# A change to a kernel

A Trainium2 kernel in raw Bass. Each change is traced through the code before it is run; then its result is given, and at the end why.

## The inputs

From the reference program:

~~~python
kernel_name = 'mk_gnn_resnorm_d4_gnn_r8_03eb74'
~~~

The reference program's inputs, by name, type and shape:

~~~text
x: float32 [1250, 1024]
src: int32 [21250]
dst: int32 [21250]
edge_type_8: int32 [21250]
L0_gnn_W: float32 [1024, 1024]
L0_gnn_b: float32 [1024]
L1_gnn_W_self0: float32 [1024, 1024]
L1_gnn_W_neigh0: float32 [1024, 1024]
L1_gnn_b0: float32 [1024]
L1_gnn_W_self1: float32 [1024, 1024]
L1_gnn_W_neigh1: float32 [1024, 1024]
L1_gnn_b1: float32 [1024]
L2_gnn_rms_w: float32 [1024]
L2_gnn_W_down: float32 [1024, 256]
L2_gnn_Wl: float32 [256, 256]
L2_gnn_Wr: float32 [256, 256]
L2_gnn_att: float32 [4, 64]
L2_gnn_W_up: float32 [256, 1024]
L3_gnn_weight: float32 [8, 1024, 1024]
L3_gnn_root: float32 [1024, 1024]
L3_gnn_bias: float32 [1024]
L3_gnn_w_gate: float32 [2048, 1024]
L3_gnn_b_gate: float32 [1024]
~~~

## The kernel

This version passes the check below. Parts that the changes do not touch are left out, as marked.

~~~python
from contextlib import ExitStack
import concourse.bass as bass
from concourse import mybir
F32 = mybir.dt.float32
F32R = mybir.dt.float32r
F16 = mybir.dt.float16
I32 = mybir.dt.int32
ALU = mybir.AluOpType
ACT = mybir.ActivationFunctionType
AX = mybir.AxisListType
N = 1250
D = 1024
NT = 10
EP = 125
ET = 170
NREL = 8
ROWS = [128] * 9 + [98]
HW = [640, 610]
HC = [[(0, 384), (384, 256)], [(0, 384), (384, 226)]]
CH = [(0, 418), (418, 416), (834, 416)]
# ... lines 21 to 25 left out
XS = 1024.0
# ... lines 27 to 32 left out
class Queue:
# ... lines 34 to 36 left out
    def wait(self, tok):
        sem, v = tok
        if v > self.seen.get(sem, 0):
            self.seen[sem] = v
            self.items.append(lambda e: e.wait_ge(sem.h, v))
    def put(self, fn, deps, sem, k):
        last = {}
        for s, v in deps:
            last[s] = max(v, last.get(s, 0))
        for t in last.items():
            self.wait(t)
        if sem is None:
            self.items.append(fn)
            return None
        sem.n += k
        self.items.append(lambda e: fn(e).then_inc(sem.h, k))
        return (sem, sem.n)
# ... lines 54 to 60 stand in the diff
        def sem(name):
# ... lines 62 to 69 stand in the diff
        X1 = dram("X1", (N, D))
        X2 = dram("X2", (N, D))
# ... lines 72 to 77 stand in the diff
        P, V, A, G = sem("P"), sem("V"), sem("A"), sem("G")
        dmas = []
        def dsem(name):
            s = sem(name)
            dmas.append(s)
            return s
        def pe(fn, *deps):
            return PE.put(fn, deps, P, 1)
        def dv(fn, *deps, chain=True):
            if chain:
                DV.wait((V, V.n))
            return DV.put(fn, deps, V, 1)
        def ac(fn, *deps):
            return AC.put(fn, deps, A, 1)
        def pl(fn, *deps):
            return PL.put(fn, deps, G, 1)
        def dma(q, s, o, i, *deps, scattered=False):
            return q.put(lambda e: e.dma_start(o, i, allow_slow_non_contiguous=scattered), deps, s, 16)
        def barrier(also=()):
            for q in (PE, DV, AC, SP):
                for s in (P, V, A, *bar_dmas, *also):
                    q.wait((s, s.n))
        banks = [ctx.enter_context(nc.psum_tensor(f"ps{i}", [128, 512], F32)) for i in range(8)]
        free = [[] for _ in range(8)]
        turn = [0]
        def bank(n=8):
            b = turn[0] % n
            turn[0] += 1
            return b, banks[b]
        def mm(b, ap, pairs, *deps):
            for t in (*free[b], *deps):
                PE.wait(t)
            n = len(pairs)
            for q, (l, r) in enumerate(pairs):
                f = (lambda e, l=l, r=r, q=q: e.matmul(ap, l, r, start=(q == 0), stop=(q == n - 1)))
                tok = PE.put(f, (), P if q == n - 1 else None, 1)
            return tok
        ident = at("ident", [128, 128], F32, 0)
# ... lines 116 to 130 left out
        rw = at("rw", [128, 8], F32, 17.625)
        brel = at("brel", [128, 8], F32, 17.65625)
        bg = at("bg", [128, 8], F32, 17.6875)
# ... lines 134 to 139 left out
        mvb = at("mvb", [128, NT, 2], F32, 18.28125)
        rsd = at("rsd", [128, NT], F32, 18.375)
        vpe = at("vpe", [128, NT], F32, 18.4375)
        nmr = at("nmr", [128, NT], F32, 18.5)
        stb = at("stb", [128, NT, 4, 6], F32, 18.5625)
        O = 19.5
# ... lines 146 to 161 left out
        s_e = dsem("s_e")
        for n, a in enumerate((src, dst, ety)):
            t_e = dma(SP, s_e, ei[:, n, :], a.rearrange("(p t) -> p t", t=ET))
        s_z0 = [dsem(f"s_z0{i}") for i in range(3)]
# ... lines 166 to 168 left out
        s_w0 = dsem("s_w0")
        wt = at("wt", [128, 8, D], F32, O + 40)
# ... lines 171 to 173 left out
        s_bc = dsem("s_bc")
        t_b = dma(SP, s_bc, bc[:, :], b0.rearrange("(a n) -> a n", a=1).broadcast_to([128, D]))
        s_z1 = dsem("s_z1")
# ... lines 177 to 189 left out
        def dedupe(w, t0, n):
            for g in range(t0, t0 + n, 4):
                ts = list(range(g, min(g + 4, t0 + n)))
                b, ps = bank()
                for t in free[b]:
                    PE.wait(t)
# ... lines 196 to 228 left out
        s_t0 = [dsem(f"s_t0{i}") for i in range(3)]
# ... lines 230 to 234 left out
        bar_dmas = []
        yraw = at("yraw", [128, NT, D], F32, O)
        t_ones = dv(lambda e: e.memset(mvb[:, :, :], 1.0), chain=False)
        more = (None for q in range(5) for _ in dedupe(1, 34 * q, 34))
# ... lines 239 to 249 left out
        for _ in more:
# ... lines 251 to 253 left out
        s_sl = [dsem(f"s_sl{i}") for i in range(5)]
# ... lines 255 to 274 left out
        s_bd = dsem("s_bd")
        for k in range(NT):
            t_bd = dma(SP, s_bd, BD[128 * k:128 * k + ROWS[k], :], bp[0:ROWS[k], k, :].bitcast(F32), t_bp)
        pv = psd[:, 0:20].rearrange("p (i c) -> p i c", c=2)
        dv(lambda e: e.tensor_copy(deg[:, 0:9], pv[:, 0:9, 0]), t_d)
        free[bd] = [dv(lambda e: e.tensor_copy(deg[0:98, 9:10], pv[0:98, 9:10, 0]))]
        def rsqrt(y, v, t, deps=()):
# ... lines 282 to 287 left out
        def stats(i, j, v, deps):
            return dv(lambda e: e.bn_stats(stb[0:ROWS[i], i, j, :], v), *deps, chain=False)
        def aggregate(i, n):
            r = ROWS[i]
            return dv(lambda e: e.bn_aggr(mvb[0:r, i, :], stb[0:r, i, 0:n, :].rearrange("p a b -> p (a b)")))
        def rstd(i0, i1):
            dv(lambda e: e.tensor_scalar(out=vpe[:, i0:i1], in0=mvb[:, i0:i1, 1], scalar1=LN_EPS, scalar2=None, op0=ALU.add))
            rsqrt(rsd[:, i0:i1], vpe[:, i0:i1], nmr[:, i0:i1])
            return dv(lambda e: e.scalar_tensor_tensor(out=nmr[:, i0:i1], in0=mvb[:, i0:i1, 0], scalar=-1.0,
                                                       in1=rsd[:, i0:i1], op0=ALU.mult, op1=ALU.mult))
# ... lines 298 to 311 left out
        xT = at("xT", [128, 8, N], F32, O)
        xtl = at("xtl", [128, 8, N], F32R, O)
        xth = at("xth", [128, 8, N], F32R, O + 39.25)
        am = at("am", [128, NT, N], F32R, O + 78.5)
        zt = [at(f"zt{i}", [128, D], F32, kb) for i, kb in enumerate((3, 11.75, O + 128, O + 132))]
        s_xr = [dsem(f"s_xr{i}") for i in range(4)]
        s_xo = [dsem(f"s_xo{i}") for i in range(4)]
        def transpose_rows(i, tile, deps, split):
            r = ROWS[i]
            for h in range(2):
                b, ps = bank()
                for t in (*free[b], *deps):
                    PE.wait(t)
                for m in range(4):
                    k = 4 * h + m
                    f = (lambda e, k=k, m=m, ps=ps: e.transpose(
                        ps[:, 128 * m:128 * m + r], tile[0:r, 128 * k:128 * k + 128], ident[0:r, 0:r]))
                    tok = PE.put(f, (), P if m == 3 else None, 1)
                pv = ps[:, :].rearrange("p (m c) -> p m c", m=4)[:, :, 0:r]
                s = (slice(None), slice(4 * h, 4 * h + 4), slice(128 * i, 128 * i + r))
                if split:
                    t = ac(lambda e, pv=pv, s=s: e.activation(xth[s], pv, ACT.Copy), tok)
                    free[b] = [dv(lambda e, pv=pv, s=s: e.tensor_tensor(xtl[s], pv, xth[s].bitcast(F32), ALU.subtract),
                                  t, chain=False)]
                else:
                    free[b] = [ac(lambda e, pv=pv, s=s: e.activation(xT[s], pv, ACT.Copy), tok)]
            return tok
        def turn_counts(d):
            r = ROWS[d]
            for g in range(3):
                b, ps = bank()
                ks = list(range(4 * g, min(4 * g + 4, NT)))
                for t in free[b]:
                    PE.wait(t)
# ... lines 346 to 410 left out
        s_wp = [dsem(f"s_wp{i}") for i in range(2)]
        s_ho = [dsem(f"s_ho{i}") for i in range(5)]
        s_tx = [dsem(f"s_tx{i}") for i in range(5)]
        wp_used = [[t_bp_read[9], t_bd], [t_bp_read[9], t_bd]]
        wb_used = [[t_bp_read[5], t_bd], [t_bp_read[7], t_bd]]
# ... lines 416 to 465 left out
        for q in (DV, AC, SP):
            for t in (*stores, t_bd):
                q.wait(t)
        t_b = load_bias(bb0, t_x1)
        t_z1 = fill_counts(2)
        s_tr = dsem("s_tr")
# ... lines 472 to 474 left out
        s_em = dsem("s_em")
# ... lines 476 to 503 left out
        s_lt = [dsem(f"s_lt{i}") for i in range(NL)]
# ... lines 505 to 518 left out
        zl = [at(f"zl{i}", [128, D], F32, kb) for i, kb in enumerate(
            (11.75, O + 147.5, O + 151.5, O + 155.5, O + 159.5, O + 179.5, O + 183.5))]
        NZ = len(zl)
        s_zl = [dsem(f"s_zl{i}") for i in range(NZ)]
        s_x2 = [dsem(f"s_x2{i}") for i in range(NZ)]
        t_zl, t_x2, z_rows = {}, {}, {}
# ... lines 525 to 555 left out
        def norm_x2(i, t):
            r, a = ROWS[i], i % NZ
            t_x2[i] = ac(lambda e: e.activation(zl[a][0:r, :], zl[a][0:r, :], ACT.Identity, scale=rsd[0:r, i:i + 1],
                                                bias=nmr[0:r, i:i + 1]), t_rs[i], *t)
            t_st[i] = dma(AC, s_x2[a], X2[128 * i:128 * i + r, :], zl[a][0:r, :], t_x2[i])
# ... lines 561 to 573 stand in the diff
        dma(SP, s_wd, rw[:, :], rmsw.rearrange("(k p) -> p k", p=128), scattered=True)
        dma(SP, s_wd, wd[:, :, :], wdown.rearrange("(k p) n -> p k n", p=128), t_l1)
        dma(SP, s_wd, wlr[:, 0, :, :], wl.rearrange("(k p) n -> p k n", p=128))
        dma(SP, s_wd, wlr[:, 1, :, :], wr.rearrange("(k p) n -> p k n", p=128))
        t_wd = dma(SP, s_wd, atb[:, :],
                   att.rearrange("h d -> (h d)").rearrange("(a n) -> a n", a=1).broadcast_to([128, 256]), t_l1)
        dv(lambda e: e.tensor_tensor(t10[:, :], rsd[:, :], rsd[:, :], ALU.mult))
# ... lines 581 to 590 stand in the diff
                t = dma(SP, s_zl[a], zl[a][0:r, :], ZD[128 * n:128 * n + r, :], t_p, t_st[i], *z_rows[n])
# ... lines 592 to 602 stand in the diff
        t_kept = [t_st[i] for i in range(NT)]
        t_on = dv(lambda e: e.memset(xlx[:, :, :, 64:65], 1.0), t_p, *t_kept)
        s_xl = dsem("s_xl")
        for i in range(NT):
# ... lines 607 to 614 left out
            t0 = dv(lambda e, i=i, r=r, ps=ps: e.tensor_scalar(
# ... lines 616 to 629 left out
        for i0, i1, r in ((0, 9, 128), (9, 10, 98)):
            t_ed = diag_logits(dv, zg, zh, ed, atb, xlx, xrn, i0, i1, r, t_wd)
        s_ed = dsem("s_ed")
        diag = EM.rearrange("a (b h) -> (a b) h", h=4)
        for i in range(NT):
# ... lines 635 to 644 stand in the diff
        used = [[], []]
        LAG = 8
        def put_logits(t):
            PL.put(lambda e: e.indirect_dma_start(
# ... lines 649 to 654 stand in the diff
                tok = PL.put(lambda e, buf=buf, tab=tab, row=row, a=a, m=m, t=t: e.indirect_dma_start(
                    out=buf[a][:, m, :], out_offset=None, in_=tab,
                    in_offset=bass.IndirectOffsetOnAxis(ap=ei[:, row, t:t + 1], axis=0)),
                    (t_xl, *used[a]), s_g[a], 16)
            if m == NB - 1:
                last = logits(gl[a][:, :, :], gr[a][:, :, :],
                              ee[:, t - NB + 1:t + 1, :].rearrange("p m h -> p (m h)"), NB,
                              gl[a][:, :, :], gr[a][:, :, :], tok)
# ... lines 663 to 674 stand in the diff
        NPT = 11
        pt = [at(f"pt{i}", [128, 4, 128], F32, O + 128 + 2 * i) for i in range(NPT)]
        gn = at("gn", [128, NT, 256], F32, O + 160.25)
        gT = at("gT", [128, 2, N], F32, O + 170.25)
        wu = at("wu", [128, 2, D], F32, O + 180.25)
# ... lines 680 to 686 stand in the diff
        pturn = [0]
        parts_of, t_sum, t_gn = {}, {}, {}
# ... lines 689 to 694 left out
        s_nb = [dsem(f"s_nb{i}") for i in range(2)]
# ... lines 696 to 710 left out
        def turn_over(i, h):
            r, s = ROWS[i], (4 * i + h) % 6
            parts_of[i, h] = []
            for g in range(3):
                ks = list(range(4 * g, min(4 * g + 4, NT)))
                b, ps = bank(6)
                for t in (*free[b], t_exp[i, h]):
                    PE.wait(t)
# ... lines 719 to 724 left out
                for kk, rk in ([(ks, 128)] if g < 2 else [(ks[0:1], 128), (ks[1:2], 98)]):
                    m0 = kk[0] - ks[0]
                    pv = ps[0:rk, :].rearrange("p (m c) -> p m c", m=4)[:, m0:m0 + len(kk), 0:r]
# ... lines 728 to 743 left out
        def normalise(i):
            r, a, b = ROWS[i], i % 2, 6 + i % 2
            pv = banks[b][0:r, 0:260].rearrange("p (h c) -> p h c", h=4)
# ... lines 747 to 753 left out
        def turn_back(i):
            r = ROWS[i]
            b, ps = bank(6)
            for t in (*free[b], t_gn[i]):
                PE.wait(t)
            for k in range(2):
                f = (lambda e, k=k: e.transpose(
                    ps[:, 128 * k:128 * k + r], gn[0:r, i, 128 * k:128 * k + 128], ident[0:r, 0:r]))
                tok = PE.put(f, (), P if k == 1 else None, 1)
            free[b] = [ac(lambda e: e.activation(
# ... lines 764 to 769 stand in the diff
        exponentials(0, 1)
        heads = [(i, h) for i in range(NT) for h in range(4)]
        for g, (i, h) in enumerate(heads):
# ... lines 773 to 792 left out
        s_2l = dsem("s_2l")
        t_2l = [dma(SP, s_2l, z3[i][0:ROWS[i], :], X2[128 * i:128 * i + ROWS[i], :], *eb_used[0],
                    *(eb_used[1] if i > 3 else ())) for i in range(NT)][-1]
        bar_dmas = [*s_eb, s_wd]
        barrier()
        mh = at("mh", [128, 8, 640], F32R, O)
        ml = at("ml", [128, 8, 640], F32R, O + 20)
        xh = at("xh", [128, NT, D], F16, O + 40)
        xo = at("xo", [128, NT, D], F16, O + 60)
        a16 = [at(f"a16{i}", [128, NT, 640], F16, O + 80 + 12.5 * i) for i in range(2)]
# ... lines 803 to 851 stand in the diff
                b, ps = bank()
                c = slice(512 * j, 512 * j + 512)
                tok = mm(b, ps[0:r, :], [(gT[:, k, 128 * i:128 * i + r], wu[:, k, c]) for k in range(2)], t_gT, t_wu)
# ... lines 855 to 859 left out
            if i in (4, 9):
                t_rs = rstd(i - 4, i + 1)
                for q in range(i - 4, i + 1):
                    r = ROWS[q]
                    t1 = ac(lambda e, r=r, q=q: e.activation(z3[q][0:r, :], z3[q][0:r, :], ACT.Identity,
                                                             scale=rsd[0:r, q:q + 1], bias=nmr[0:r, q:q + 1]), t_rs)
                    t1 = ac(lambda e, r=r, q=q: e.mul(xh[0:r, q, :], z3[q][0:r, :], XS), t1)
# ... lines 867 to 872 stand in the diff
            t = dv(lambda e: e.tensor_tensor(ml[:, f, o0:o0 + cn], src_ap, mh[:, f, o0:o0 + cn].bitcast(F32),
                                             ALU.subtract), t, chain=False)
# ... lines 875 to 899 stand in the diff
            w_lo(n)
        def add_scaled(rel):
            def evac(o, c, c0, o0, cn, b, ps, tok):
                q = tmp_n[0] % 3
# ... lines 904 to 914 stand in the diff
                                                in_=a16[n % 2][:, :, 0:HW[halves[n][0]]].rearrange("p k d -> p d k"),
                                                axis=AX.X, op=ALU.add), t)
        t_as = total_counts(0, t_cnt)
        for n, (h, rel) in enumerate(halves):
            av = a16[n % 2]
# ... lines 920 to 933 left out
            for o in weigh(h, add_scaled(rel)):
                if n + 1 < len(halves):
                    if o < 5:
                        load_counts(n + 1, 2 * o)
# ... lines 938 to 948 stand in the diff
                for q, x in enumerate((xh, xo)):
                    PE.items.append(lambda e, m=m, i=i, r=r, q=q, x=x: e.matmul(
                        ps[:, 128 * m:128 * m + r], x[0:r, i, 128 * o:128 * o + 128], ident16[0:r, 0:r],
# ... lines 952 to 975 stand in the diff
                bx, px = bank()
                for t in free[bx]:
# ... lines 978 to 984 stand in the diff
                    op1=ALU.add), t, tx, chain=False)
                t3 = dv(lambda e: e.tensor_tensor(zz[q][:, 0:cn], zz[q][:, 0:cn], tmp[q][:, 0:cn], ALU.mult), t1, t2)
# ... lines 987 to 1029 stand in the diff
        @block.sync
        def _(e):
            SP.run(e)
        @block.tensor
        def _(e):
            PE.run(e)
        @block.vector
        def _(e):
            DV.run(e)
        @block.scalar
        def _(e):
            AC.run(e)
        @block.gpsimd
        def _(e):
            PL.run(e)
def diag_logits(dv, zg, zh, ed, atb, xlx, xrn, i0, i1, r, dep):
    for i in range(i0, i1):
        dv(lambda e, i=i: e.tensor_tensor(zg[0:r, i, :].rearrange("p (h d) -> p h d", h=4), xlx[0:r, i, :, 0:64],
                                          xrn[0:r, i, :].rearrange("p (h d) -> p h d", h=4), ALU.add), dep)
        dv(lambda e, i=i: e.scalar_tensor_tensor(out=zh[0:r, i, :], in0=zg[0:r, i, :], scalar=0.2, in1=zg[0:r, i, :],
                                                 op0=ALU.mult, op1=ALU.max))
        dv(lambda e, i=i: e.tensor_tensor(zg[0:r, i, :], zh[0:r, i, :], atb[0:r, :], ALU.mult))
        t = dv(lambda e, i=i: e.tensor_reduce(out=ed[0:r, i, :], in_=zg[0:r, i, :].rearrange("p (h d) -> p h d", h=4),
                                              axis=AX.X, op=ALU.add))
# ... lines 1054 to 1060 stand in the diff
    import concourse.bacc as bacc
    from concourse.bass_utils import run_bass_kernel_spmd
# ... lines 1063 to 1070 stand in the diff
            a = a[0] if len(a) == 1 else a
        a = np.ascontiguousarray(a)
        arrays[f"in_{name}"] = a
        args.append(nc.dram_tensor(f"in_{name}", a.shape, mybir.dt.from_np(a.dtype), kind="ExternalInput").ap())
    args.append(nc.dram_tensor("out_0", (N, D), F32, kind="ExternalOutput").ap())
# ... lines 1076 to 1078 left out
~~~

## The check

Each version is built for the chip and then run in the instruction-level simulator with its race detector on. The run must end, and the outputs must be finite and agree with the reference within bounds. A version can fail by a data race, a semaphore race, a deadlock, NaN or inf, wrong values, a read of memory that it has not written, or a refusal by the build. The simulator fills memory that was never written with NaN and refuses most reads of bytes that still belong to an earlier tile. The race detector takes semaphore waits and drains, with what follows from them, as order. Queue order serves between TensorE's matmuls and transposes, except in the row-tile case below; on another engine it does not order a compute instruction's write after an earlier compute instruction's read, whatever the distance. It also counts as data races, when nothing orders them, two engines on one PSUM bank and 32-partition quadrant, reads included; two matmuls from different row tiles of one tiling mode into one bank and quadrant; and two Pool instructions in which different Q7 cores both read or both write the same 16 partitions, the cores being counted from each operand's start partition. A wait on an engine's compute instruction covers its earlier compute instructions. Most reads of SBUF or PSUM bytes last written under another tensor's name are refused, padding included.

## Change 1, to the kernel above

~~~diff
--- before.py
+++ after.py
@@ -54,7 +54,7 @@
     def run(self, e):
         for f in self.items:
             f(e)
-def program(nc, x, xt, src, dst, ety, w0, b0, ws0, wn0, bb0, ws1, wn1, bb1, rmsw, wdown, wl, wr, att, wup,
+def program(nc, x, xt, src, dst, ety, w0, b0, ws0, wn0, bb0, ws1, wn1, bb1, rmsw, wdown, wl, wr, att, wup, wupt,
             wrel, root, bias, wgate, bgate, out):
     ctx = ExitStack()
     with ctx:
@@ -62,8 +62,8 @@
             return Sem(ctx.enter_context(nc.semaphore(name)))
         def at(name, shape, dt, kb):
             return nc.alloc_sbuf_tensor_at(name, shape, dt, offset=BASE + int(kb * KB))
-        def dram(name, shape):
-            return nc.dram_tensor(name, shape, F32, kind="Internal").ap()
+        def dram(name, shape, dt=F32):
+            return nc.dram_tensor(name, shape, dt, kind="Internal").ap()
         T0 = [dram(f"T0_{i}", (TPAD, N)) for i in range(3)]
         TR = dram("TR", (RPAD, N))
         EM = dram("EM", (TPAD, N * 4))
@@ -72,6 +72,9 @@
         HD = dram("HD", (N, D))
         ZD = dram("ZD", (N, D))
         BD = dram("BD", (N, N))
+        XW = dram("XW", (2, 8, 128, N))
+        WW = dram("WW", (2, 8, 128, 2, 2, 128))
+        GD = dram("GD", (2, 128, 2, 2, 640))
         XL = dram("XL", (N, 256))
         XR = dram("XR", (N, 256))
         PE, DV, AC, PL, SP = Queue(), Queue(), Queue(), Queue(), Queue()
@@ -561,13 +564,14 @@
         t_rs, t_st = {}, {}
         wd = at("wd", [128, 8, 256], F32, O + 127.5)
         wlr = at("wlr", [128, 2, 2, 256], F32, O + 135.5)
-        xd = at("xd", [128, 2, N], F32, O + 40)
+        xd = at("xd", [128, 2, N], F32, O + 94.5)
+        wds = at("wds", [128, 2, 8, 256], F32R, O + 78.5)
         xlx = at("xlx", [128, NT, 4, 65], F32, O + 150)
         xrn = at("xrn", [128, NT, 256], F32, O + 160.25)
         atb = at("atb", [128, 256], F32, O + 171)
-        zg = at("zg", [128, NT, 256], F32, O)
-        zh = at("zh", [128, NT, 256], F32, O + 10)
-        ed = at("ed", [128, NT, 4], F32, O + 20)
+        zg = at("zg", [128, NT, 256], F32, O + 104.5)
+        zh = at("zh", [128, NT, 256], F32, O + 114.5)
+        ed = at("ed", [128, NT, 4], F32, O + 187.5)
         s_wd = dsem("s_wd")
         sage(ws1, wn1, first, turn_h, finish_outer)
         t_l1 = (P, P.n)
@@ -581,10 +585,11 @@
         dv(lambda e: e.tensor_tensor(t10[:, :], t10[:, :], mvb[:, :, 1], ALU.mult))
         dv(lambda e: e.tensor_scalar(out=vpe[:, :], in0=t10[:, :], scalar1=RMS_EPS, scalar2=None, op0=ALU.add))
         t_rms = rsqrt(rms[:, :], vpe[:, :], t10[:, :])
-        t_wd2 = dv(lambda e: e.tensor_tensor(wd[:, :, :], wd[:, :, :], rw[:, :, None].broadcast_to([128, 8, 256]), ALU.mult),
-                   t_wd)
+        t = dv(lambda e: e.tensor_tensor(wd[:, :, :], wd[:, :, :], rw[:, :, None].broadcast_to([128, 8, 256]), ALU.mult), t_wd)
+        t = ac(lambda e: e.activation(wds[:, 0, :, :], wd[:, :, :], ACT.Copy), t)
+        t_wd2 = dv(lambda e: e.tensor_tensor(wds[:, 1, :, :], wd[:, :, :], wds[:, 0, :, :].bitcast(F32), ALU.subtract), t)
         for i in range(NT):
-            t_p = transpose_rows(i, zl[i % NZ], [t_x2[i]], False)
+            t_p = transpose_rows(i, zl[i % NZ], [t_x2[i]], True)
             n = i + NZ
             if n < NT:
                 r, a = ROWS[n], n % NZ
@@ -592,11 +597,13 @@
                 norm_x2(n, (t,))
             if i in (3, 6, 9):
                 c0, cn = CH[i // 3 - 1]
-                t_xt = (A, A.n)
+                t_xt = (V, V.n)
                 for o in range(2):
                     b, ps = bank()
-                    tok = mm(b, ps[:, 0:cn], [(wd[:, k, 128 * o:128 * o + 128], xT[:, k, c0:c0 + cn]) for k in range(8)],
-                             t_wd2, t_xt)
+                    oo = slice(128 * o, 128 * o + 128)
+                    tok = mm(b, ps[:, 0:cn], [p for k in range(8) for p in (
+                        (wds[:, 0, k, oo], xth[:, k, c0:c0 + cn]), (wds[:, 0, k, oo], xtl[:, k, c0:c0 + cn]),
+                        (wds[:, 1, k, oo], xth[:, k, c0:c0 + cn]))], t_wd2, t_xt)
                     free[b] = [ac(lambda e, o=o, c0=c0, cn=cn, ps=ps: e.activation(
                         xd[:, o, c0:c0 + cn], ps[:, 0:cn], ACT.Copy), tok)]
         t_xd = (A, A.n)
@@ -635,10 +642,103 @@
             r = ROWS[i]
             a0 = 128 * i * (N + 1)
             t_dg = dma(AC, s_ed, diag[a0:a0 + (r - 1) * (N + 1) + 1:N + 1, :], ed[0:r, i, :], t_ed, t_em)
+        def weights(tiles, raw, parts, sems, raw_used, parts_used):
+            t_raw, t_hi, t_w = {}, {}, {}
+            def load(n):
+                if n < len(tiles):
+                    t_raw[n] = dma(SP, sems[n % 3], raw[n % 3][:, :, :], tiles[n], *raw_used[n % 3])
+            def hi(n):
+                if n < len(tiles):
+                    t_hi[n] = ac(lambda e: e.activation(parts[n % 3][:, 0, :, :], raw[n % 3][:, :, :], ACT.Copy),
+                                 t_raw[n], *parts_used[n % 3])
+            def lo(n):
+                if n < len(tiles):
+                    t_w[n] = dv(lambda e: e.tensor_tensor(parts[n % 3][:, 1, :, :], raw[n % 3][:, :, :],
+                                                          parts[n % 3][:, 0, :, :].bitcast(F32), ALU.subtract),
+                                t_hi[n], chain=False)
+                    raw_used[n % 3] = [t_w[n]]
+            return load, hi, lo, t_w
+        wraw2 = [at(f"wraw2{i}", [128, 8, 128], F32, O + 172.25 + 4 * i) for i in range(3)]
+        whl2 = [at(f"whl2{i}", [128, 2, 8, 128], F32R, O + 78.5 + 8 * i) for i in range(3)]
+        wut = at("wut", [128, 8, 256], F32, O + 104.5)
+        wus = at("wus", [128, 2, 8, 256], F32R, O + 112.5)
+        ones = at("ones", [128, 128], F32, 0.5)
+        wmean = at("wmean", [128, 256], F32, 15.75)
+        xw_t = [at(f"xw_t{i}", [128, 418], F32, 1 + 1.65625 * i) for i in range(3)]
+        wa_t = at("wa_t", [128, 256], F32, 6)
+        wb_t = [at(f"wb_t{i}", [128, 2, 2, 128], F32R, 11.75 + 2 * i) for i in range(2)]
+        s_xw = [dsem(f"s_xw{i}") for i in range(3)]
+        s_ww = [dsem(f"s_ww{i}") for i in range(2)]
+        s_w2 = [dsem(f"s_w2{i}") for i in range(3)]
+        s_wut = dsem("s_wut")
+        dv(lambda e: e.memset(ones[:, :], 1.0))
+        t_early = [t_ed, (P, P.n), *t_kept]
+        tiles2 = [w[o] for w in (root, wgate[1]) for o in range(8)]
+        whl_used2 = [list(t_early) for _ in range(3)]
+        load2, hi2, lo2, t_w2 = weights(tiles2, wraw2, whl2, s_w2, [t_early] * 3, whl_used2)
+        tt_done = [(s, s.n) for s in (*s_ho, *s_tx)] + t_kept
+        t_wut = dma(SP, s_wut, wut[:, :, :], wupt, *t_early)
+        def meanwhile():
+            b, ps = bank()
+            tok = mm(b, ps[:, 0:256], [(ones[:, :], wut[:, k, :]) for k in range(8)], t_wut, (V, V.n))
+            free[b] = [dv(lambda e, ps=ps: e.tensor_scalar(out=wmean[:, :], in0=ps[:, 0:256], scalar1=1.0 / D, scalar2=None,
+                                                           op0=ALU.mult), tok, *tt_done, chain=False)]
+            t = dv(lambda e: e.tensor_tensor(wut[:, :, :], wut[:, :, :], wmean[:, None, :].broadcast_to([128, 8, 256]),
+                                             ALU.subtract))
+            t = ac(lambda e: e.activation(wus[:, 0, :, :], wut[:, :, :], ACT.Copy), t)
+            t_wus = dv(lambda e: e.tensor_tensor(wus[:, 1, :, :], wut[:, :, :], wus[:, 0, :, :].bitcast(F32), ALU.subtract), t)
+            for n in range(3):
+                load2(n)
+            for n in range(2):
+                hi2(n)
+                lo2(n)
+            xw_used = [tt_done] * 3
+            wa_used = list(tt_done)
+            wb_used = [tt_done] * 2
+            m = 0
+            yield
+            for n in range(16):
+                hi2(n + 2)
+                load2(n + 3)
+                w = whl2[n % 3]
+                b, ps = bank()
+                tok = mm(b, ps[:, 0:256], [p for k in range(8) for p in (
+                    (w[:, 0, k, :], wus[:, 0, k, :]), (w[:, 0, k, :], wus[:, 1, k, :]), (w[:, 1, k, :], wus[:, 0, k, :]))],
+                    t_w2[n], t_wus)
+                free[b] = [ac(lambda e, ps=ps: e.activation(wa_t[:, :], ps[:, 0:256], ACT.Copy), tok, *wa_used)]
+                t_wa = free[b][0]
+                for c0, cn in CH:
+                    a = m % 3
+                    m += 1
+                    b, ps = bank()
+                    tok = mm(b, ps[:, 0:cn], [p for k in range(8) for p in (
+                        (w[:, 0, k, :], xth[:, k, c0:c0 + cn]), (w[:, 0, k, :], xtl[:, k, c0:c0 + cn]),
+                        (w[:, 1, k, :], xth[:, k, c0:c0 + cn]))])
+                    free[b] = [ac(lambda e, ps=ps, a=a, cn=cn: e.activation(xw_t[a][:, 0:cn], ps[:, 0:cn], ACT.Copy),
+                                  tok, *xw_used[a])]
+                    xw_used[a] = [dma(AC, s_xw[a], XW[n // 8, n % 8, :, c0:c0 + cn], xw_t[a][:, 0:cn], free[b][0])]
+                b, ps = bank()
+                for t in (*free[b], t_wa):
+                    PE.wait(t)
+                for g in range(2):
+                    f = (lambda e, g=g, ps=ps: e.transpose(
+                        ps[:, 128 * g:128 * g + 128], wa_t[:, 128 * g:128 * g + 128], ident[:, :]))
+                    tok = PE.put(f, (), P if g else None, 1)
+                wa_used = [tok]
+                whl_used2[n % 3][:] = [tok]
+                a = n % 2
+                pv = ps[:, 0:256].rearrange("p (g c) -> p g c", g=2)
+                t = ac(lambda e, pv=pv, a=a: e.activation(wb_t[a][:, 0, :, :], pv, ACT.Copy), tok, *wb_used[a])
+                t = dv(lambda e, pv=pv, a=a: e.tensor_tensor(wb_t[a][:, 1, :, :], pv, wb_t[a][:, 0, :, :].bitcast(F32),
+                                                             ALU.subtract), t, *wb_used[a], chain=False)
+                free[b] = [t]
+                wb_used[a] = [dma(AC, s_ww[a], WW[n // 8, n % 8], wb_t[a][:, :, :, :].bitcast(F32), t)]
+                lo2(n + 2)
+                yield
         NB = 5
-        gl = [at(f"gl{i}", [EP, NB, 256], F32, O + 40 + 5 * i) for i in range(2)]
-        gr = [at(f"gr{i}", [EP, NB, 256], F32, O + 50 + 5 * i) for i in range(2)]
-        ee = at("ee", [EP, ET, 4], F32, O + 60)
+        gl = [at(f"gl{i}", [EP, NB, 256], F32, O + 129 + 5 * i) for i in range(2)]
+        gr = [at(f"gr{i}", [EP, NB, 256], F32, O + 139 + 5 * i) for i in range(2)]
+        ee = at("ee", [EP, ET, 4], F32, O + 184.5)
         s_g = [dsem(f"s_g{i}") for i in range(2)]
         s_sc = dsem("s_sc")
         t_ee = {}
@@ -649,6 +749,8 @@
                 out=diag, out_offset=bass.IndirectOffsetOnAxis(ap=adr[:, 0, t:t + 1], axis=0),
                 in_=ee[:, t, :], in_offset=None, bounds_check=TPAD * N - 1, oob_is_err=True),
                 (t_ee[t], t_dg, (s_sc, s_sc.n)), s_sc, 16)
+        other = meanwhile()
+        next(other)
         for t in range(ET):
             a, m = (t // NB) % 2, t % NB
             for buf, tab, row in ((gl, XL, 0), (gr, XR, 1)):
@@ -663,12 +765,13 @@
                 used[a] = [last]
                 for q in range(t - NB + 1, t + 1):
                     t_ee[q] = last
+                next(other, None)
             if t >= LAG:
                 put_logits(t - LAG)
         for t in range(ET - LAG, ET):
             put_logits(t)
         t_sc = (s_sc, s_sc.n)
-        bar_dmas = [s_wd, s_xl, s_ed, *s_g]
+        bar_dmas = [s_wd, s_xl, s_ed, *s_g, *s_xw, *s_ww]
         barrier()
         eb = [at(f"eb{i}", [128, N, 4], F32, O + 19.75 * i) for i in range(2)]
         pb = [at(f"pb{i}", [128, N], F32, O + 40 + 4.90625 * i) for i in range(6)]
@@ -680,7 +783,6 @@
         mx = at("mx", [128, 2, 4], F32, O + 69.5)
         rd = at("rd", [128, 2, 4], F32, O + 69.5625)
         s_eb = [dsem(f"s_eb{i}") for i in range(2)]
-        t_wu = dma(SP, s_wd, wu[:, :, :], wup.rearrange("(k p) n -> p k n", p=128))
         t_exp, t_eb, eb_used, t_max = {}, {}, [[], []], {}
         pt_used = [[] for _ in range(NPT)]
         pb_used = [[] for _ in range(6)]
@@ -764,6 +866,7 @@
                 gT[:, :, 128 * i:128 * i + r], ps[:, 0:256].rearrange("p (k c) -> p k c", k=2)[:, :, 0:r], ACT.Copy), tok)]
         load_logits(0)
         load_logits(1)
+        t_wu = dma(SP, s_wd, wu[:, :, :], wup.rearrange("(k p) n -> p k n", p=128), t_sc)
         for h in range(4):
             maxima(0, h)
         exponentials(0, 0)
@@ -803,49 +906,43 @@
         acc = at("acc", [128, 8, N], F32, O + 121)
         wraw = [at(f"wraw{i}", [128, 8, 128], F32, O + 160.25 + 4 * i) for i in range(3)]
         whl = [at(f"whl{i}", [128, 2, 8, 128], F32R, O + (105, 113, 172.25)[i]) for i in range(3)]
-        ar = [at(f"ar{i}", [128, 640], F32, 1 + 2.5 * i) for i in range(4)]
-        asum = at("asum", [128, 640], F32, O + 180.25)
-        ib = at("ib", [128, 640], F32, O + 182.75)
-        tmp = [at(f"tmp{i}", [128, 384], F32, 11 + 1.5 * i) for i in range(3)]
-        s_ar = [dsem(f"s_ar{i}") for i in range(4)]
+        NA = 3
+        ar = [at(f"ar{i}", [128, 640], F32, 1 + 2.5 * i) for i in range(NA)]
+        tmp = [at(f"tmp{i}", [128, 384], F32, 8.5 + 1.5 * i) for i in range(3)]
+        asum = at("asum", [128, 640], F32, 13)
+        ib = at("ib", [128, 640], F32, O + 180.25)
+        rsb = at("rsb", [128, N], F32, O + 182.75)
+        gs = at("gs", [128, 2, 2, 640], F32R, O + 92.5)
+        ws = [at(f"ws{i}", [128, 2, 2, 128], F32R, kb) for i, kb in enumerate((O + 102.5, 15.5, O + 168.25))]
+        s_ws = [dsem(f"s_ws{i}") for i in range(3)]
+        s_gd = dsem("s_gd")
+        s_g2 = dsem("s_g2")
+        s_acc = dsem("s_acc")
+        s_ar = [dsem(f"s_ar{i}") for i in range(NA)]
         s_wq = [dsem(f"s_wq{i}") for i in range(3)]
         s_br = dsem("s_br")
         dma(SP, s_br, brel[:, :], bias.rearrange("(k p) -> p k", p=128), scattered=True)
         t_br = dma(SP, s_br, bg[:, :], bgate.rearrange("(k p) -> p k", p=128), scattered=True)
-        ar_used = [[] for _ in range(4)]
+        ar_used = [[] for _ in range(NA)]
         a_free = [[], []]
-        t_pad = [dv(lambda e, a=a: e.memset(a16[a][:, 9, :], 0.0), chain=False) for a in range(2)][-1]
+        t_pad = [dv(lambda e: e.memset(a16[0][:, 9, :], 0.0), chain=False)]
         halves = [(h, rel) for rel in range(NREL) for h in range(2)]
         def load_counts(n, k):
-            (h, rel), q, rk = halves[n], (NT * n + k) % 4, ROWS[k]
+            (h, rel), q, rk = halves[n], (NT * n + k) % NA, ROWS[k]
             w = HW[h]
             t0 = dma(SP, s_ar[q], ar[q][0:rk, 0:w], TR[rel * N + 128 * k:rel * N + 128 * k + rk, 640 * h:640 * h + w],
                      t_tr, *ar_used[q])
-            t = ac(lambda e: e.activation(a16[n % 2][0:rk, k, 0:w], ar[q][0:rk, 0:w], ACT.Copy), t0, t_pad, *a_free[n % 2])
+            t = ac(lambda e: e.activation(a16[n % 2][0:rk, k, 0:w], ar[q][0:rk, 0:w], ACT.Copy), t0, t_pad[n % 2],
+                   *a_free[n % 2])
             ar_used[q] = [t]
             return t
-        wlist = [wrel[rel, o] for h, rel in halves for o in range(8)]
-        wlist += [w[o] for _ in range(2) for w in (root, wgate[1], wgate[0]) for o in range(8)]
-        t_raw, t_hi, t_w = {}, {}, {}
+        wlist = [wrel[rel, o] for h, rel in halves for o in range(8)] + [wgate[0][o] for _ in range(2) for o in range(8)]
         raw_used = [[], [], []]
         whl_used = [[], [], []]
-        def w_load(n):
-            if n < len(wlist):
-                t_raw[n] = dma(SP, s_wq[n % 3], wraw[n % 3][:, :, :], wlist[n], *raw_used[n % 3])
-        def w_hi(n):
-            if n < len(wlist):
-                t_hi[n] = ac(lambda e: e.activation(whl[n % 3][:, 0, :, :], wraw[n % 3][:, :, :], ACT.Copy),
-                             t_raw[n], *whl_used[n % 3])
-        def w_lo(n):
-            if n < len(wlist):
-                t_w[n] = dv(lambda e: e.tensor_tensor(whl[n % 3][:, 1, :, :], wraw[n % 3][:, :, :],
-                                                      whl[n % 3][:, 0, :, :].bitcast(F32), ALU.subtract),
-                            t_hi[n], chain=False)
-                raw_used[n % 3] = [t_w[n]]
+        w_load, w_hi, w_lo, t_w = weights(wlist, wraw, whl, s_wq, raw_used, whl_used)
+        t_acc0 = dma(SP, s_acc, acc[:, :, :], XW[0].rearrange("o p n -> p o n"))
         for n in range(2):
             w_load(n)
-        ones = at("ones", [128, 128], F32, 0.5)
-        dv(lambda e: e.memset(ones[:, :], 1.0))
         for i in range(NT):
             r = ROWS[i]
             for j in range(2):
@@ -867,6 +964,54 @@
                     t_x3 = dv(lambda e, r=r, q=q: e.scalar_tensor_tensor(
                         out=xo[0:r, q, :], in0=z3[q][0:r, :], scalar=XS, in1=xh[0:r, q, :], op0=ALU.mult,
                         op1=ALU.subtract), t1, chain=False)
+        t_last = (P, P.n)
+        for g in range(3):
+            ks = list(range(4 * g, min(4 * g + 4, NT)))
+            b, ps = bank()
+            for m, i in enumerate(ks):
+                r = ROWS[i]
+                tok = mm(b, ps[:, 128 * m:128 * m + r], [(rsd[0:r, i:i + 1].broadcast_to([r, 128]), ident[0:r, 0:r])], t_rs)
+            w = sum(ROWS[i] for i in ks)
+            free[b] = [ac(lambda e, ps=ps, g=g, w=w: e.activation(rsb[:, 512 * g:512 * g + w], ps[:, 0:w], ACT.Copy), tok)]
+        t_rsb = free[b][0]
+        t_gs = dv(lambda e: e.tensor_tensor(gT[:, :, :], gT[:, :, :], rsb[:, None, :].broadcast_to([128, 2, N]), ALU.mult),
+                  t_rsb, chain=False)
+        t_xs = [pl(lambda e, o=o: e.tensor_tensor(acc[:, o, :], acc[:, o, :], rsb[:, :], ALU.mult), t_acc0, t_rsb)
+                for o in range(8)]
+        ws_n = [0]
+        ws_used = [[], [], [t_last]]
+        def load_ws(p, o):
+            n = ws_n[0] % 3
+            ws_n[0] += 1
+            return n, dma(PL, s_ws[n], ws[n][:, :, :, :], WW[p, o], *ws_used[n])
+        def up(n, o0, cn):
+            return [p for k in range(2) for p in ((ws[n][:, 0, k, :], gs[:, 0, k, o0:o0 + cn]),
+                                                  (ws[n][:, 0, k, :], gs[:, 1, k, o0:o0 + cn]),
+                                                  (ws[n][:, 1, k, :], gs[:, 0, k, o0:o0 + cn]))]
+        t_gd = ()
+        wsq = [load_ws(0, 0), load_ws(0, 1)]
+        for h in range(2):
+            hs = slice(640 * h, 640 * h + HW[h])
+            t = ac(lambda e, hs=hs, h=h: e.activation(gs[:, 0, :, 0:HW[h]], gT[:, :, hs], ACT.Copy), t_gs, (P, P.n), *t_gd)
+            t = dv(lambda e, hs=hs, h=h: e.tensor_tensor(gs[:, 1, :, 0:HW[h]], gT[:, :, hs],
+                                                         gs[:, 0, :, 0:HW[h]].bitcast(F32), ALU.subtract),
+                   t, (P, P.n), *t_gd, chain=False)
+            t_gd = (dma(SP, s_gd, GD[h, :, :, :, 0:HW[h]], gs[:, :, :, 0:HW[h]].bitcast(F32), t),)
+            for o in range(8):
+                n, t_ws = wsq.pop(0)
+                if 8 * h + o + 2 < 16:
+                    wsq.append(load_ws(0, (o + 2) % 8))
+                for o0, cn in HC[h]:
+                    b, ps = bank()
+                    tok = mm(b, ps[:, 0:cn], up(n, o0, cn), t_ws, t)
+                    av = acc[:, o, 640 * h + o0:640 * h + o0 + cn]
+                    free[b] = [dv(lambda e, ps=ps, o=o, cn=cn, av=av: e.scalar_tensor_tensor(
+                        out=av, in0=ps[:, 0:cn], scalar=brel[:, o:o + 1], in1=av, op0=ALU.add, op1=ALU.add),
+                        tok, t_xs[o], t_br, chain=False)]
+                ws_used[n] = [tok]
+        t_init = (P, P.n)
+        a_free[1] = [*t_gd, t_init]
+        t_pad.append(dv(lambda e: e.memset(a16[1][:, 9, :], 0.0), *a_free[1], chain=False))
         t_m = [[], []]
         def split_m(f, c, o0, cn, src_ap, *deps):
             t = ac(lambda e: e.activation(mh[:, f, o0:o0 + cn], src_ap, ACT.Copy), *deps)
@@ -875,25 +1020,27 @@
             t_m[c] = [t]
             return t
         step = [0]
-        def weigh(h, evac, *deps):
+        def weigh(h, evac, more=None, ready=None):
             for o in range(8):
                 n = step[0]
                 step[0] += 1
                 w_hi(n + 2)
-                w_load(n + 3) if n + 3 not in t_raw else None
+                w_load(n + 3)
                 hi, lo = whl[n % 3][:, 0], whl[n % 3][:, 1]
                 for c, (o0, cn) in enumerate(HC[h]):
                     b, ps = bank()
                     tok = mm(b, ps[:, 0:cn], [p for k in range(8) for p in (
                         (hi[:, k, :], mh[:, k, o0:o0 + cn]), (hi[:, k, :], ml[:, k, o0:o0 + cn]),
-                        (lo[:, k, :], mh[:, k, o0:o0 + cn]))], t_w[n], *t_m[c])
+                        (lo[:, k, :], mh[:, k, o0:o0 + cn]))] + (more(o, o0, cn) if more else []), t_w[n], *t_m[c],
+                        *(ready(o) if ready else ()))
                     evac(o, c, 640 * h + o0, o0, cn, b, ps, tok)
                 whl_used[n % 3] = [tok]
                 w_lo(n + 2)
                 yield o
         tmp_n = [0]
         t_acc = {}
-        raw_used[2] = [t_x3]
+        raw_used[2] = [t_gs, t_init]
+        whl_used[2] = [t_gs, *t_gd]
         w_load(2)
         for n in range(2):
             w_hi(n)
@@ -904,11 +1051,7 @@
                 tmp_n[0] += 1
                 t = dv(lambda e: e.tensor_tensor(tmp[q][:, 0:cn], ps[:, 0:cn], ib[:, o0:o0 + cn], ALU.mult), tok, chain=False)
                 free[b] = [t]
-                if rel == 0:
-                    dv(lambda e: e.tensor_scalar(out=acc[:, o, c0:c0 + cn], in0=tmp[q][:, 0:cn], scalar1=brel[:, o:o + 1],
-                                                 scalar2=None, op0=ALU.add), t, t_br, t_x3)
-                else:
-                    dv(lambda e: e.tensor_tensor(acc[:, o, c0:c0 + cn], tmp[q][:, 0:cn], acc[:, o, c0:c0 + cn], ALU.add), t)
+                dv(lambda e: e.tensor_tensor(acc[:, o, c0:c0 + cn], tmp[q][:, 0:cn], acc[:, o, c0:c0 + cn], ALU.add), t)
             return evac
         def total_counts(n, t):
             return dv(lambda e: e.tensor_reduce(out=asum[:, 0:HW[halves[n][0]]],
@@ -938,11 +1081,27 @@
                         t_cnt = load_counts(n + 1, 2 * o + 1)
                     if o == 6:
                         t_as = total_counts(n + 1, t_cnt)
-        zx = at("zx", [128, 8, 640], F32, O + 80)
-        zz = [at(f"zz{i}", [128, 384], F32, 1 + 1.5 * i) for i in range(3)]
-        on = [at(f"on{i}", [128, D], F32, O + 80 + 4 * i) for i in range(5)]
-        s_out = dsem("s_out")
-        t_out = ()
+        on = [at(f"on{i}", [128, D], F32, O + 80 + 4 * i) for i in range(3)]
+        on_end = [at(f"on_end{i}", [128, D], F32, O + 4 * i) for i in range(5)]
+        zz = [at(f"zz{i}", [128, 384], F32, 13 + 1.5 * i) for i in range(3)]
+        xs = [at(f"xs{i}", [128, 640], F32, 1 + 2.5 * i) for i in range(3)]
+        ws = [at(f"wt{i}", [128, 2, 2, 128], F32R, O + (102.5, 180.25)[i]) for i in range(2)]
+        s_xs = [dsem(f"s_xs{i}") for i in range(3)]
+        s_out = [dsem(f"s_out{i}") for i in range(8)]
+        ws_used = [[(P, P.n), (V, V.n)] for _ in range(2)]
+        xs_used = [[(A, A.n)] for _ in range(3)]
+        gs_used = [(P, P.n)]
+        on_used = [[] for _ in range(3)]
+        gate_n = [0]
+        t_xw = {}
+        def gate_load(h, o):
+            n = gate_n[0]
+            gate_n[0] += 1
+            q, a, w = n % 2, n % 3, HW[h]
+            t0 = dma(PL, s_ws[q], ws[q][:, :, :, :], WW[1, o], *ws_used[q])
+            t1 = dma(SP, s_xs[a], xs[a][:, 0:w], XW[1, o, :, 640 * h:640 * h + w], *xs_used[a])
+            t_xw[h, o] = q, a, t0, pl(lambda e: e.tensor_tensor(xs[a][:, 0:w], xs[a][:, 0:w], rsb[:, 640 * h:640 * h + w],
+                                                               ALU.mult), t1)
         def x_turned(o, tiles, ps):
             for m, i in enumerate(tiles):
                 r = ROWS[i]
@@ -952,24 +1111,14 @@
                         start=(q == 0), stop=(q == 1))) if (m, q) != (len(tiles) - 1, 1) else None
             return PE.put(lambda e: e.matmul(ps[:, 128 * m:128 * m + r], x[0:r, i, 128 * o:128 * o + 128],
                                              ident16[0:r, 0:r], start=False, stop=True), (), P, 1)
+        prior = ()
         for h in range(2):
             tiles = [[5 * h, 5 * h + 1, 5 * h + 2], [5 * h + 3, 5 * h + 4]]
-            for f in range(8):
-                for c, (o0, cn) in enumerate(HC[h]):
-                    b, ps = bank()
-                    for t in free[b]:
-                        PE.wait(t)
-                    tok = x_turned(f, tiles[c], ps)
-                    free[b] = [split_m(f, c, o0, cn, ps[:, 0:cn], tok)]
-            def add_root(o, c, c0, o0, cn, b, ps, tok):
-                free[b] = [dv(lambda e: e.scalar_tensor_tensor(
-                    out=acc[:, o, c0:c0 + cn], in0=ps[:, 0:cn], scalar=1.0 / XS, in1=acc[:, o, c0:c0 + cn],
-                    op0=ALU.mult, op1=ALU.add), tok)]
-                t_acc[o, c] = free[b][0]
-            def keep_zx(o, c, c0, o0, cn, b, ps, tok):
-                free[b] = [dv(lambda e: e.tensor_scalar(
-                    out=zx[:, o, o0:o0 + cn], in0=ps[:, 0:cn], scalar1=1.0 / XS, scalar2=bg[:, o:o + 1],
-                    op0=ALU.mult, op1=ALU.add), tok, *t_out, t_br, chain=False)]
+            t_g2 = dma(PL, s_g2, gs[:, :, :, 0:HW[h]], GD[h, :, :, :, 0:HW[h]], *gs_used)
+            gate_load(h, 0)
+            gate_load(h, 1)
+            def more(o, o0, cn):
+                return up(t_xw[h, o][0], o0, cn)
             def gate(o, c, c0, o0, cn, b, ps, tok):
                 q = tmp_n[0] % 3
                 tmp_n[0] += 1
@@ -978,7 +1127,12 @@
                     PE.wait(t)
                 tx = x_turned(o, tiles[c], px)
                 t = ac(lambda e: e.activation(tmp[q][:, 0:cn], acc[:, o, c0:c0 + cn], ACT.Tanh), (V, V.n))
-                t1 = dv(lambda e: e.tensor_tensor(zz[q][:, 0:cn], ps[:, 0:cn], zx[:, o, o0:o0 + cn], ALU.add), tok, chain=False)
+                xa = xs[t_xw[h, o][1]]
+                t1 = dv(lambda e: e.scalar_tensor_tensor(
+                    out=zz[q][:, 0:cn], in0=ps[:, 0:cn], scalar=bg[:, o:o + 1], in1=xa[:, o0:o0 + cn], op0=ALU.add,
+                    op1=ALU.add), tok, t_xw[h, o][3], chain=False)
+                xs_used[t_xw[h, o][1]] = [t1]
+                ws_used[t_xw[h, o][0]] = [tok]
                 free[b] = [t1]
                 t2 = dv(lambda e: e.scalar_tensor_tensor(
                     out=tmp[q][:, 0:cn], in0=px[:, 0:cn], scalar=-1.0 / XS, in1=tmp[q][:, 0:cn], op0=ALU.mult,
@@ -987,43 +1141,48 @@
                 free[bx] = [dv(lambda e: e.scalar_tensor_tensor(
                     out=acc[:, o, c0:c0 + cn], in0=px[:, 0:cn], scalar=2.0 / XS, in1=zz[q][:, 0:cn], op0=ALU.mult,
                     op1=ALU.add), t3)]
-            for o in weigh(h, add_root):
-                pass
-            for o in weigh(h, keep_zx):
-                pass
             for f in range(8):
                 for c, (o0, cn) in enumerate(HC[h]):
-                    split_m(f, c, o0, cn, acc[:, f, 640 * h + o0:640 * h + o0 + cn], t_acc[f, c], (P, P.n))
-            for o in weigh(h, gate):
-                pass
+                    split_m(f, c, o0, cn, acc[:, f, 640 * h + o0:640 * h + o0 + cn], (V, V.n), (P, P.n), *prior)
+            for o in weigh(h, gate, more=more, ready=lambda o: (t_xw[h, o][2], t_g2)):
+                if o + 2 < 8:
+                    gate_load(h, o + 2)
+            gs_used = [(P, P.n)]
             t_r = (V, V.n)
-            for m, i in enumerate(range(5 * h, 5 * h + 5)):
-                r = ROWS[i]
-                for j in range(2):
-                    b, ps = bank()
-                    for t in (*free[b], t_r):
-                        PE.wait(t)
-                    for q in range(4):
-                        f = (lambda e, q=q, j=j, ps=ps, i=i, r=r: e.transpose(
-                            ps[0:r, 128 * q:128 * q + 128], acc[:, 4 * j + q, 128 * i:128 * i + r], ident[:, :]))
-                        tok = PE.put(f, (), P if q == 3 else None, 1)
-                    t = ac(lambda e, j=j, ps=ps, r=r, m=m: e.activation(
-                        on[m][0:r, 512 * j:512 * j + 512], ps[0:r, :], ACT.Copy), tok, t_r)
-                    free[b] = [t]
-                    stats(i, j, on[m][0:r, 512 * j:512 * j + 512], (t,))
-                aggregate(i, 2)
-            t_rs = rstd(5 * h, 5 * h + 5)
-            for m, i in enumerate(range(5 * h, 5 * h + 5)):
-                r = ROWS[i]
-                if m % 2:
-                    t = ac(lambda e, r=r, i=i, m=m: e.activation(
-                        on[m][0:r, :], on[m][0:r, :], ACT.Identity, scale=rsd[0:r, i:i + 1], bias=nmr[0:r, i:i + 1]),
-                        t_rs, (A, A.n))
-                else:
-                    t = dv(lambda e, r=r, i=i, m=m: e.tensor_scalar(
-                        out=on[m][0:r, :], in0=on[m][0:r, :], scalar1=mvb[0:r, i, 0:1], scalar2=rsd[0:r, i:i + 1],
-                        op0=ALU.subtract, op1=ALU.mult), (A, A.n), chain=False)
-                t_out = (dma(SP, s_out, out[128 * i:128 * i + r, :], on[m][0:r, :], t),)
+            for batch in ((0, 1, 2), (3, 4)) if h == 0 else ((0, 1, 2, 3, 4),):
+                for m in batch:
+                    i = 5 * h + m
+                    r, to = ROWS[i], on[m % 3] if h == 0 else on_end[m]
+                    for j in range(2):
+                        b, ps = bank()
+                        for t in (*free[b], t_r):
+                            PE.wait(t)
+                        for q in range(4):
+                            f = (lambda e, q=q, j=j, ps=ps, i=i, r=r: e.transpose(
+                                ps[0:r, 128 * q:128 * q + 128], acc[:, 4 * j + q, 128 * i:128 * i + r], ident[:, :]))
+                            tok = PE.put(f, (), P if q == 3 else None, 1)
+                        t = ac(lambda e, j=j, ps=ps, r=r, to=to: e.activation(
+                            to[0:r, 512 * j:512 * j + 512], ps[0:r, :], ACT.Copy), tok, t_r, *(on_used[m % 3] if h == 0 else ()))
+                        free[b] = [t]
+                        stats(i, j, to[0:r, 512 * j:512 * j + 512], (t,))
+                    aggregate(i, 2)
+                t_rs = rstd(5 * h + batch[0], 5 * h + batch[-1] + 1)
+                for m in batch:
+                    i = 5 * h + m
+                    r, to = ROWS[i], on[m % 3] if h == 0 else on_end[m]
+                    if m % 2:
+                        t = ac(lambda e, r=r, i=i, to=to: e.activation(
+                            to[0:r, :], to[0:r, :], ACT.Identity, scale=rsd[0:r, i:i + 1], bias=nmr[0:r, i:i + 1]),
+                            t_rs, (A, A.n))
+                    else:
+                        t = dv(lambda e, r=r, i=i, to=to: e.tensor_scalar(
+                            out=to[0:r, :], in0=to[0:r, :], scalar1=mvb[0:r, i, 0:1], scalar2=rsd[0:r, i:i + 1],
+                            op0=ALU.subtract, op1=ALU.mult), (A, A.n), chain=False)
+                    n = m % 3 if h == 0 else 3 + m
+                    t = dma(SP, s_out[n], out[128 * i:128 * i + r, :], to[0:r, :], t)
+                    if h == 0:
+                        on_used[m % 3] = [t]
+            prior = ()
         for s in dmas:
             SP.wait((s, s.n))
         block = ctx.enter_context(nc.Block())
@@ -1054,7 +1213,7 @@
     return t
 _INS = ["x", "x_t", "src", "dst", "edge_type_8", "L0_gnn_W", "L0_gnn_b", "L1_gnn_W_self0", "L1_gnn_W_neigh0", "L1_gnn_b0",
         "L1_gnn_W_self1", "L1_gnn_W_neigh1", "L1_gnn_b1", "L2_gnn_rms_w", "L2_gnn_W_down", "L2_gnn_Wl", "L2_gnn_Wr",
-        "L2_gnn_att", "L2_gnn_W_up", "L3_gnn_weight", "L3_gnn_root", "L3_gnn_bias", "L3_gnn_w_gate", "L3_gnn_b_gate"]
+        "L2_gnn_att", "L2_gnn_W_up", "W_up_t", "L3_gnn_weight", "L3_gnn_root", "L3_gnn_bias", "L3_gnn_w_gate", "L3_gnn_b_gate"]
 _TILED = ("L1_gnn_W_self0", "L1_gnn_W_neigh0", "L1_gnn_W_self1", "L1_gnn_W_neigh1", "L3_gnn_weight", "L3_gnn_root", "L3_gnn_w_gate")
 def kernel(**inputs):
     import numpy as np
@@ -1063,8 +1222,8 @@
     nc = bacc.Bacc("TRN2", target_bir_lowering=False, num_devices=1)
     arrays, args = {}, []
     for name in _INS:
-        a = np.asarray(inputs["x" if name == "x_t" else name])
-        if name in ("x_t", "L0_gnn_W"):
+        a = np.asarray(inputs[{"x_t": "x", "W_up_t": "L2_gnn_W_up"}.get(name, name)])
+        if name in ("x_t", "L0_gnn_W", "W_up_t"):
             a = a.T.reshape(8, 128, -1).transpose(1, 0, 2)
         if name in _TILED:
             a = a.reshape(-1, 8, 128, 8, 128).transpose(0, 3, 2, 1, 4)
~~~

### Trace

1. The hunks in order:
   - `wupt` argument, `dram` dtype, DRAM `XW`, `WW`, `GD`.
   - `xd` moves to O+94.5, new `wds` at O+78.5, `zg`/`zh`/`ed` to O+104.5/114.5/187.5.
   - The down projection is split into F32R parts, with `transpose_rows(..., True)`.
   - `weights` and `meanwhile` are added, with their tiles and semaphores `s_xw`, `s_ww`, `s_w2`, `s_wut`. `gl`/`gr`/`ee` move.
   - Barrier DMA list grows; the `wu` load is delayed.
   - Last layer: three `ar`, new `rsb`, `gs`, `ws`, an init phase for `acc`, shorter `wlist`.
   - Gate: `xs`, new `ws`, Pool multiplies, `on`/`on_end`, eight `s_out`.
   - Host: `W_up_t`.

2. Down projection. `wds` is 2·8·256·4 = 16 KiB, so O+78.5..94.5; `xd` is 9.77 KiB, to O+104.27. Both lie on `am`. Could sage still read `am`? The `wds` copy waits the DV multiply, which waits `t_wd`, which waits `t_l1`, taken after sage. `xth` is written by AC after the transpose token on P, so sage's matmuls are behind it. `xtl` waits that AC token. `t_xt = (V, V.n)` covers `xtl` and, through it, `xth`. Closed.

3. Diagonal logits. `zg` O+104.5..114.5, `zh` to 124.5, `ed` O+187.5..187.66. `zl[6]` ends at 187.5. `ee` is 170·16 = 2720 B, O+184.5..187.16, below `ed`. DV waited `t_kept` at `t_on`, before it writes `ee`. No overlap is left unordered.

4. `gl`/`gr` cover O+129..149, on old `wd`, `wlr` (to 139.5) and `zl[1]` (from 147.5). The gathers wait `t_xl`. Its stores carry results of the matmuls that read `wlr`, and DV had waited `t_kept` first. The store lines are left out, but the data dependence needs them.

5. `meanwhile` slots. `load2` 0..2, `hi2`/`lo2` 0,1, then at n=0 `hi2(2)` and `load2(3)` into raw slot 0. `raw_used[0]` is `t_w[0]`, set by `lo2(0)`. At n=7: `hi2(9)` writes slot 0, last read by n=6, whose transpose token is in `whl_used2[0][:]`; `parts_used` is the same list object. At n=15 both calls exceed 16 and return. 34 `next` calls exceed the 16 iterations, so all `XW`/`WW` stores are issued.

6. Their memory. `wraw2` O+172.25..184.25 meets `zl`; `t_early` holds `t_kept` and P. `whl2` O+78.5..102.5 meets `wds`/`xd`, read by PE before `(P, P.n)`. `wut` O+104.5..112.5 waits `t_ed`. `wus` O+112.5..128.5 is written after V, past `zh` and `wd`. `xth`/`xtl` end at O+78.31 and nothing writes there until the barrier. Low tiles: `xw_t` 1..5.95, `wa_t` 6..7, `wb_t` 11.75..15.75, `wmean` 15.75..16.75, guarded by `tt_done`. The tenants of 0.5..17.6 KiB are partly left out, so `ones` at 0.5 cannot be checked against them.

7. Mathematics. `ones` by `wut` gives column sums over 1024; times 1/D gives the mean; subtracted in place after DV waited `tok`. x2 rows are normalised, so their mean is zero. LN(x2+up) then equals rsd·(x2 + centred up), and W applied gives `XW`·`rsb` plus `WW`·(`gT`·`rsb`). Transposed `wa_t` gives [j, g, c], matching `up`'s stationary `ws[n][:, 0, k, :]`. Consistent.

8. `wu` load, O+180.25..188.25, lands on `wraw2`, `ee`, `ed`. Does SP know the last scatter read `ee`? `t_sc` is in its deps, every scatter waits the previous one and `t_dg`. Closed.

9. `rsb`. Columns 0..511, 512..1023, 1024..1249 (128+98). It is written over `wu` after a P token later than `t_last`. Each bank's groups are single matmuls, so clearing bits with `start` loses nothing. `rsb` is 5000 B, ends O+187.63; `ib` ends at 182.75.

10. Does Pool skip the barrier? `barrier` lists PE, DV, AC, SP only. The Pool queue's next entries are `t_xs`, waiting `t_acc0` and `t_rsb`, which follow it. `load_ws` comes after those. It casts F32 to F32R from PL; the Trainium skill's DMA page ties a casting DMA, an F32R destination included, to GpSimd. Legal.

11. Init slots. Loads 0 and 1 first; o=0 fills slot 2, o=1 fills slot 0 with `ws_used[0]` set at the end of o=0. Total 2+8+6 = 16, matching 16 pops. `gs` O+92.5..102.5 shares `a16[1]`; the latter waits `t_gd` and `t_init`, pad memset included. `load_counts(0, k)` needs only `t_pad[0]`; index 1 exists before n=1. `whl[2]` covers `gT`: its readers AC and DV precede `t_gd`. `wraw[2]` waits `t_gs` and `t_init`.

12. Rebinding `ws`: could earlier lambdas pick up the new list? `up` and `load_ws` build their access patterns at the call, so they keep the old tensors.

13. Gate. `wlist` is 128+16 = 144, `weigh` steps 18·8 = 144. `gate_load(h, o+2)` runs after `o`'s evacuation: ws slot from `o`, xs slot from `o-1`, each with its token. For h=1, n=8 takes ws slot 0, last used by o=6. `xs` over `ar` waits A; wt1 over `ib` waits V; `gs` waits P. Matmuls wait the ws load and `t_g2`. DV reads one PSUM input and waits the Pool token. `zz` reuse has chained DV waits between.

14. Output. h=0 rotates three `on`; m=3,4 wait `on_used[0]`, `[1]`. h=1 uses `on_end` at O..20 on `mh`; AC waits the transpose token, after every matmul read. `s_out` 0..2 and 3..7 are apart.

15. Deadlock question: SP's XW load for `o+2` waits DV work of `o-1`, whose inputs were issued earlier. No cycle. `GD` h=1 is written after `t_gd` of h=0 was waited, so `s_gd` has no double flight.

16. Forecast: no printed line yields a failure. The riskiest new access is the Pool queue's loads and multiplies outside the barrier, closed by `t_acc0, t_rsb`. The remaining doubt lies in unseen low-memory tenants. A pass is expected.

Verdict before the run: it passes the check (chance of passing: 77 in 100).

### Result

The version passed the check.

## Why change 1 passed

A near version read memory that it had not written, or went out of bounds:

~~~text
RuntimeError: Attempt to read data for sbuf tensor gs_211 (id: 168) accessed memory that's potentially conflicting with
  - gs2_215 (line 64, 
~~~

From that version to this one:

~~~diff
--- before.py
+++ after.py
@@ -1082,5 +1082,4 @@
                     if o == 6:
                         t_as = total_counts(n + 1, t_cnt)
-        gs2 = at("gs2", [128, 2, 2, 640], F32R, O + 92.5)
         on = [at(f"on{i}", [128, D], F32, O + 80 + 4 * i) for i in range(3)]
         on_end = [at(f"on_end{i}", [128, D], F32, O + 4 * i) for i in range(5)]
@@ -1116,5 +1115,5 @@
         for h in range(2):
             tiles = [[5 * h, 5 * h + 1, 5 * h + 2], [5 * h + 3, 5 * h + 4]]
-            t_g2 = dma(PL, s_g2, gs2[:, :, :, 0:HW[h]], GD[h, :, :, :, 0:HW[h]], *gs_used)
+            t_g2 = dma(PL, s_g2, gs[:, :, :, 0:HW[h]], GD[h, :, :, :, 0:HW[h]], *gs_used)
             gate_load(h, 0)
             gate_load(h, 1)
~~~

The place most easily broken is the reload of the scaled activations for the gate. `up` reads `gs[:, 0, k, o0:o0 + cn]` and `gs[:, 1, k, o0:o0 + cn]` both in the init phase and, through `more`, in `weigh(h, gate, ...)`. Between them `a16[1]` (from O + 92.5, 12.5 KiB) is written over the 10 KiB of `gs`, so the bytes must be written again under the name that `up` uses. The line `t_g2 = dma(PL, s_g2, gs[:, :, :, 0:HW[h]], GD[h, ...], *gs_used)` does that, and `ready` makes the gate matmuls wait on `t_g2`.

The near version put a second tensor `gs2` at the same O + 92.5 and loaded that, while `up` still read `gs`. Its message names the pair, a read of `gs_211` conflicting with `gs2_215`; the deciding rule is the check's: most reads of SBUF or PSUM bytes last written under another tensor's name are refused, this one included. The address, dtype and wait are the same in both, so on a chip the near version would likely read the same bytes; not run.

The `ws` list is safe otherwise: it is rebound, and `up` looks `ws` up when called, so loads and reads both use `wt0`/`wt1`.

The trace in hindsight. Steps 11 and 13 carried the forecast: step 11 found `gs` sharing memory with `a16[1]`, step 13 had the gate matmuls wait on `t_g2`. Neither asked under which name the reload writes; step 12 put the name question to `ws` alone, and step 16 ranked Pool's place outside the barrier as riskiest. So the demonstrated risk was closed in order but not in name. Step 4 rested on left-out store lines, and step 6 left the low-memory tenants of `ones` open; the pass settles both for the simulator's check only.

To carry over. When a change reloads a buffer after another tensor has used its bytes, compare the name in the load with the name that each later reader resolves, helper functions such as `up` included; equal offsets and a correct wait do not satisfy this check.
